# A change to a kernel

A Trainium2 kernel in raw Bass. Each change is traced through the code before it is run; then its result is given, and at the end why.

## The inputs

The reference program's inputs, by name, type and shape:

~~~text
x: float32 [1, 4096, 512]
ctx_1024: float32 [1, 3202, 512]
g_xattn: float32 [1]
g_ffn: float32 [1]
L0_xattn_w_sim: float32 [1536]
L0_xattn_b_sim: float32 [1]
L0_xattn_W_qv: float32 [2048, 512]
L0_xattn_b_qv: float32 [512]
L0_ffn_w_router: float32 [512, 8]
L0_ffn_b_router: float32 [8]
L0_ffn_w1: float32 [8, 512, 2048]
L0_ffn_b1: float32 [8, 2048]
L0_ffn_w2: float32 [8, 2048, 512]
L0_ffn_b2: float32 [8, 512]
~~~

## The kernel

This version passes the check below. Parts that the changes do not touch are left out, as marked.

~~~python
from contextlib import ExitStack
import concourse.bass as bass
from concourse import mybir
ALU = mybir.AluOpType
ACT = mybir.ActivationFunctionType
F32 = mybir.dt.float32
F16 = mybir.dt.float16
I32 = mybir.dt.int32
U32 = mybir.dt.uint32
AX = mybir.AxisListType
RMAX = bass.bass_isa.ReduceOp.max
P = 128
# ... lines 13 to 22 left out
    def __init__(self, eng, sem, call, per, start=0):
        self.eng, self.sem, self.per, self.n = eng, sem, per, 0
# ... lines 25 to 40 left out
def cutter(arena):
    off = [0]
    def take(shape, dtype, at=None):
        n = 1
        for s in shape:
            n *= s
        words = n * (2 if dtype == F16 else 4) // 4
        a = off[0] if at is None else at
        if at is None:
            off[0] += words
        assert a + words <= arena.shape[1], (a + words, arena.shape)
        v = arena[:, a:a + words]
        if dtype != F32:
            v = v.bitcast(dtype)
        names = "abcdef"[:len(shape)]
        if len(shape) > 1:
            v = v.rearrange(f"p ({' '.join(names)}) -> p {' '.join(names)}",
                            **{names[i]: shape[i] for i in range(1, len(shape))})
        return v
    return take, off
class ExpertWeights:
    CH = 8
    SK = 6
    def __init__(self, nc, st, arena, at, w1, b1, w2):
        def sem(name):
            return st.enter_context(nc.semaphore(name))
        self.w1, self.b1, self.w2 = w1, b1, w2
        self.E, self.D, self.F = E, D, F = w1.shape
        self.KD, self.KF = D // P, F // P
        take, _ = cutter(arena[:, at:])
        self.w1s = take([2, self.KD * F], F16)
        self.w2s = None
# ... lines 73 to 75 left out
        self.wp2, self.s1, self.s2, self.inv1, self.inv2, self.hb, self.hp2, self.sh = (
            take([1], F32) for _ in range(8))
        self.en = take([E], F32)
# ... lines 79 to 84 left out
    def load(self, sp, e, second):
        D, F, KF = self.D, self.F, self.KF
        for c in range(4):
            if second:
                src = self.w2[bass.ds(e, 1), c * (F // 4):(c + 1) * (F // 4), :]\
                    .rearrange("o (j p) d -> p (o j) d", p=P)
                dst = self.raw.rearrange("p (j d) -> p j d", d=D)[:, c * (KF // 4):(c + 1) * (KF // 4), :]
            else:
                src = self.w1[bass.ds(e, 1), c * P:(c + 1) * P, :].rearrange("o p f -> (o p) f")
# ... lines 94 to 109 left out
    def scales(self, dve, u, second):
# ... lines 111 to 115 left out
        if second:
            s.step(dve.tensor_scalar(self.s2.bitcast(I32), wp2.bitcast(I32), -1, float((254 + TOP) << 23),
                                     ALU.mult, ALU.add))
            s.link(dve.tensor_scalar(self.inv2, wp2, hp2[:, 0:1], 2.0 ** (-2 * TOP), ALU.mult, ALU.mult))
            s.n += 2
            dve.sem_inc(self.s_step, 2)
        else:
            s.step(dve.tensor_scalar(self.s1.bitcast(I32), wp2.bitcast(I32), -1, float((254 + TOP) << 23),
                                     ALU.mult, ALU.add))
            s.link(dve.scalar_tensor_tensor(out=hb, in0=mw, scalar=float(self.D), in1=self.mb, op0=ALU.mult,
                                            op1=ALU.add))
            s.link(dve.tensor_scalar(hp2.bitcast(I32), hb.bitcast(I32), EXPONENT, None, ALU.bitwise_and))
            dve.tensor_scalar(self.inv1, wp2, 2.0 ** -TOP / LN_SCALE, None, ALU.mult)
            s.link(dve.tensor_scalar(self.sh.bitcast(I32), hp2.bitcast(I32), -1, float((254 + TOP) << 23),
                                     ALU.mult, ALU.add))
    def split(self, second):
        return (self.w2s, self.s2) if second else (self.w1s, self.s1)
    def high_part(self, act, u, c, second):
# ... lines 134 to 137 left out
        act.mul(w[:, 0, c * n:(c + 1) * n], self.raw[:, c * n:(c + 1) * n], sc[:, 0:1]).then_inc(self.s_hi, 1)
# ... lines 139 to 145 left out
class MergeOperands:
    def __init__(self, nc, st, arena, at, NB, w_qv, b_qv, g_x, g_f, w_r, b_r, hc):
        def sem(name):
            return st.enter_context(nc.semaphore(name))
        self.w_qv, self.b_qv, self.g_x, self.g_f, self.w_r, self.b_r, self.hc = w_qv, b_qv, g_x, g_f, w_r, b_r, hc
        self.D = D = w_qv.shape[1]
        self.KD = KD = D // P
        self.FT = FT = 3 * KD
        E = w_r.shape[1]
        take, off = cutter(arena)
        self.Wt = take([FT, 2, D], F16)
        late = take([2 * KD, D], F32)
        self.ft, self.x2 = [None] * 2, [None] * 2
        self.ft[0], self.x2[0] = take([3, 2, KD, 256], F16), take([2, D], F32)
# ... lines 160 to 162 left out
        self.ft[1], self.x2[1] = take([3, 2, KD, 256], F16), take([2, D], F32)
# ... lines 164 to 166 left out
        take, _ = cutter(arena[:, at:])
        self.bqb, self.brb = take([D], F32), take([E], F32)
        self.wr, self.wrs = take([KD, E], F32), take([KD, 2, E], F16)
        self.mx = take([5], F32)
        self.u, self.up2, self.sig, self.rp2, self.rsc = (take([1], F32) for _ in range(5))
        self.sc3 = take([3], F32)
        self.cY, self.cR, self.tx, self.tf, self.rw = (take([1], F32) for _ in range(5))
# ... lines 174 to 182 left out
    def load_feats(self, sp, feats, b, v):
        sp.dma_start_transpose(self.ft[v].rearrange("p f s k i -> p (f s k) i"),
                               feats[bass.ds(b * 256, 256)].rearrange("i f s d -> i (f s d)"))\
            .then_inc(self.f_loaded[v], 16)
    def load_x(self, sp, x, b, v):
        sp.dma_start(self.x2[v], x[bass.ds(b * 256, 256), :].rearrange("(q p) d -> p q d", p=P))\
# ... lines 189 to 195 left out
    def load_weights(self, eng, n):
        part = slice(n * self.KD, (n + 1) * self.KD)
        eng.dma_start(self.W[n], self.w_qv.rearrange("(c p) d -> p c d", p=P)[:, part, :])\
           .then_inc(self.w_loaded[n], 16)
    def sum_part(self, act, n):
# ... lines 201 to 204 left out
        act.activation(self.Wt.rearrange("p c s d -> p (c s d)")[:, 0:size],
# ... lines 206 to 215 left out
    def scales(self, dve):
# ... lines 217 to 220 left out
        s.link(dve.scalar_tensor_tensor(out=t1[:, 0:1], in0=mx[:, 3:4], scalar=32.0, in1=mx[:, 0:1],
                                        op0=ALU.mult, op1=ALU.add))
# ... lines 223 to 228 left out
        s.link(dve.tensor_scalar(sig.bitcast(I32), up2.bitcast(I32), -1, float((254 + TOP) << 23),
                                 ALU.mult, ALU.add))
# ... lines 231 to 234 left out
    def router_scale(self, dve):
# ... lines 236 to 241 left out
        s.link(dve.tensor_scalar(rsc.bitcast(I32), rp2.bitcast(I32), -1, float((254 + TOP) << 23),
                                 ALU.mult, ALU.add))
# ... lines 244 to 253 left out
    def fold_part(self, dve, k):
# ... lines 255 to 258 left out
        s.step(dve.scalar_tensor_tensor(out=self.W[0][:, k, :], in0=self.W[3][:, k, :],
                                        scalar=self.hcn[:, k:k + 1], in1=self.W[0][:, k, :], op0=ALU.mult,
                                        op1=ALU.add))
# ... lines 262 to 272 left out
    def high(self, act, n):
        k = self.ORDER[n]
        act.wait_ge(self.prep, self.scaled if k >= self.KD else self.folded)
        act.mul(self.Wt[:, k, 0, :], self.W[k // self.KD][:, k % self.KD, :], self.sc3[:, k // self.KD:k // self.KD + 1]).then_inc(self.w_hi, 1)
    def merge(self, pe, q, out):
        pe.wait_ge(self.f_loaded[0], 16)
        for n, k in enumerate(self.ORDER):
            pe.wait_ge(self.w_lo, n + 1)
            for s, r in ((0, 0), (0, 1), (1, 0)):
                mm = pe.matmul(out[:, q, :], self.ft[0][:, k // self.KD, s, k % self.KD, q * P:(q + 1) * P],
                               self.Wt[:, k, r, :], start=(n + s + r == 0), stop=(n == self.FT - 1 and s == 1))
        mm.then_inc(self.y_done, 1)
    def low(self, dve, n):
        k = self.ORDER[n]
        dve.wait_ge(self.w_hi, n + 1)
        dve.scalar_tensor_tensor(out=self.Wt[:, k, 1, :], in0=self.W[k // self.KD][:, k % self.KD, :],
                                 scalar=self.sc3[:, k // self.KD:k // self.KD + 1],
                                 in1=self.Wt[:, k, 0, :], op0=ALU.mult, op1=ALU.subtract).then_inc(self.w_lo, 1)
def attention(nc, st, ps, arena, cst, x, ctx, w_sim, b_sim, feats, rows, hc_out, mg):
    D = x.shape[1]
    KD = D // P
    NI, J = x.shape[0], ctx.shape[0]
# ... lines 295 to 312 left out
    take, off = cutter(arena)
    ctxT = take([2 * KD, JT * P], F16)
    qT = take([QT, 2 * KD, P], F16)
    assert off[0] == mg.queries
    qh = take([QT, 2, D], F16)
    eh = take([QT, 2, D], F16)
# ... lines 319 to 322 left out
    S = take([2, J + -J % 4], F32)
    assert off[0] >= mg.end
    at = off[0]
    ctxN = take([JT, 2, D], F16)
    raw = take([JT, D], F32, at + 4 * D)
    at = off[0]
    PT = take([LAST, 2 * TC, P], F16)
    junk = take([CW * TC], F16, at + 4 * D)
    PTl = take([3, P], F16)
    stage = take([2, 2, CW], F16)
    stl = take([3, P], F16)
    xs = take([XR, QT, D], F32)
    feat = take([2, 2, 2, D], F16)
    hq, ehs, tmp, acc = (take([D], F32) for _ in range(4))
    blank = take([rows.shape[1]], F32)
    wmx = take([2], F32)
    bound, qp2, qscale, qrow = (take([1], F32) for _ in range(4))
    ew, ewt = take([U], F32), take([QT], F32)
    csum, gp2, gscale, sinv, pscale = (take([NC], F32) for _ in range(5))
    gmax, gms = take([1], F32), take([1], F32)
    vmax, vp2, vinv, hqs = (take([1], F32) for _ in range(4))
    mxc, ls = take([2, NC], F32), take([2, NC], F32)
    m, neg, R = take([2], F32), take([2], F32), take([2], F32)
# ... lines 346 to 348 left out
    gtop, ngt, f, fw = (take([1], F32) for _ in range(4))
    lneps, warm = take([1], F32), take([1], F32)
    ident, identf, onesf = cst["ident"], cst["identf"], cst["onesf"]
    hc, wtot, cinv_g = hc_out["hc"], hc_out["wtot"], hc_out["ctx_inv"]
    rowbuf = (row0, hq)
    psS = [ps[:, n, :] for n in range(4)]
    psO = [ps[:, 4 + n, :] for n in range(2)]
    psN = [ps[:, 4 + n, 0:NC] for n in range(2)]
    psV = ps[:, 7, 0:P]
    psT = [ps[:, 6 + n, :].bitcast(F16).rearrange("p (k i) -> p k i", i=P) for n in range(2)]
    psQ = ps[:, 3, :].bitcast(F16).rearrange("p (k i) -> p k i", i=P)
    psY_first = ps[:, 2:4, :]
    psX, psH = ps[:, 0, 0:P], ps[:, 1, 0:KD + 1]
    def sem(name):
        return st.enter_context(nc.semaphore(name))
# ... lines 364 to 377 left out
        sem(s) for s in ("qk_done", "scores_ready", "max_done", "m_step", "exp_done", "hi_done", "p_ready",
                         "l_step", "av_done"))
# ... lines 380 to 394 left out
    def xrow(b, q):
        return xs[:, bass.ds(b % XR, 1), q, :].rearrange("p o d -> p (o d)")
    def sync(sp):
        def load_x(b):
# ... lines 399 to 401 left out
            sp.dma_start(xs[:, bass.ds(b % XR, 1)].rearrange("p o q d -> p (o q) d"),
                         x[bass.ds(b * IB, IB), :].rearrange("(q p) d -> p q d", p=P)).then_inc(x_loaded, 16)
# ... lines 404 to 429 left out
        def store_e(b):
            sp.wait_ge(ln_lo, QT * (b + 1))
            apart(sp, sp_passed)
            sp.dma_start(feats[bass.ds(b * IB, IB), 0].rearrange("(q p) s d -> p q (s d)", p=P),
                         eh.rearrange("p q s d -> p q (s d)")).then_inc(e_out, 16)
        def store_f(u, par):
            sp.wait_ge(f_lo, 2 * u + 2)
            apart(sp, sp_passed)
            sp.dma_start(feats[bass.ds(u * P, P), 1:3].rearrange("p f s d -> p (f s d)"),
                         feat[:, par].rearrange("p f s d -> p (f s d)")).then_inc(f_out[par], 16)
        def blank_rows(t, n):
            sp.dma_start(rows.rearrange("(t p) c -> p t c", p=P)[:, bass.ds(t, n), :], bcast(blank, n))\
# ... lines 442 to 519 left out
        with sp.Fori(2, NB - 2) as b:
# ... lines 521 to 528 left out
    def gpsimd(pool):
# ... lines 530 to 540 left out
        pool.iota(blank[:, D:D + 1].bitcast(U32), pattern=[[0, 1]], base=NI, channel_multiplier=0)\
            .then_inc(made, 1)
        mg.reduce_max(pool)
    def vector(dve):
# ... lines 545 to 565 left out
        def norm_weight(b):
            s = Steps(dve, ew_step, b, EK)
            dve.wait_ge(ln_step, LK * (b + 1))
            for q in range(QT):
                if q:
                    s.wait()
                if isinstance(b, int):
                    s.step(dve.tensor_tensor_reduce(out=tmp, in0=xrow(b, q), in1=w1b, scale=1.0, scalar=0.0,
                                                    op0=ALU.mult, op1=ALU.add, accum_out=ewt[:, q:q + 1]))
                else:
                    dve.tensor_tensor(tmp, xrow(b, q), w1b, ALU.mult).then_inc(ew_made, 1)
                    dve.wait_ge(ew_made, QT * (b - 3) + q + 1)
                    s.step(dve.tensor_reduce(ewt[:, q:q + 1], tmp, AX.X, ALU.add))
            s.wait()
            s.step(dve.tensor_scalar(ew[:, bass.ds(b * QT, QT)], ewt, 1 / LN_SCALE, bs[:, 0:1], ALU.mult, ALU.add))
        def query_rows(u, b, q, row, at):
# ... lines 582 to 587 left out
            s.step(dve.scalar_tensor_tensor(out=row, in0=w23b[:, 0, :], scalar=qscale[:, 0:1], in1=row,
                                            op0=ALU.mult, op1=ALU.add))
# ... lines 590 to 592 left out
        def chunk_scale(c):
# ... lines 594 to 596 left out
            s.link(dve.tensor_scalar(p2.bitcast(I32), psN[c % 2][:, c:c + 1].bitcast(I32), 0.5, float(127 << 22),
                                     ALU.mult, ALU.add))
            s.link(dve.tensor_scalar(p2.bitcast(I32), p2.bitcast(I32), EXPONENT, None, ALU.bitwise_and))
            s.step(dve.tensor_scalar(gscale[:, c:c + 1].bitcast(I32), p2.bitcast(I32), -1, float((254 + TOP) << 23),
                                     ALU.mult, ALU.add))
            s.step(dve.tensor_scalar(sinv[:, c:c + 1], p2, qp2[:, 0:1], 2.0 ** (-2 * TOP), ALU.mult, ALU.mult))
        def common_scale():
# ... lines 604 to 606 left out
            s.link(dve.tensor_scalar(gms.bitcast(I32), gmax.bitcast(I32), -1, float((254 + TOP) << 23),
                                     ALU.mult, ALU.add))
# ... lines 609 to 611 left out
        def value_scale():
# ... lines 613 to 615 left out
            s.link(dve.tensor_scalar(vp2.bitcast(I32), vp2.bitcast(I32), 0.5, float(127 << 22), ALU.mult, ALU.add))
            s.link(dve.tensor_scalar(vp2.bitcast(I32), vp2.bitcast(I32), EXPONENT, None, ALU.bitwise_and))
            s.link(dve.tensor_scalar(vinv.bitcast(I32), vp2.bitcast(I32), -1, float(254 << 23), ALU.mult, ALU.add))
# ... lines 619 to 629 left out
        def tail_low():
            low = slice(COPIES[1], COPIES[1] + JR)
# ... lines 632 to 654 left out
        def row_sum(u, par):
            s = Steps(dve, l_step, u, 2)
            dve.wait_ge(exp_done, NC * (u + 1))
            s.link(dve.tensor_reduce(lt, ls[:, par, :], AX.X, ALU.add))
            s.step(dve.reciprocal(R[:, par:par + 1], lt))
        def pool_top(u, b, par):
# ... lines 661 to 664 left out
            s.link(dve.tensor_tensor(tz[:, 1:2], m[:, par:par + 1], ew[:, bass.ds(u, 1)], ALU.add))
            s.link(dve.tensor_tensor(new, tz[:, 0:1], tz[:, 1:2], ALU.max))
            s.step(dve.tensor_scalar(npool, new, -1.0, None, ALU.mult))
        def pool_rows(u, b, q):
# ... lines 669 to 672 left out
            s.step(dve.scalar_tensor_tensor(out=acc, in0=acc, scalar=rw[:, 0:1], in1=tmp, op0=ALU.mult, op1=ALU.add))
            s.step(dve.scalar_tensor_tensor(out=wt, in0=wt, scalar=rw[:, 0:1], in1=rw[:, 1:2], op0=ALU.mult,
                                            op1=ALU.add))
            s.step(dve.tensor_copy(tz[:, 0:1], new))
        def outputs(u, b, q):
# ... lines 678 to 680 left out
            s.link(dve.tensor_scalar(hq, psO[q], R[:, q:q + 1], hqs[:, 0:1], ALU.mult, ALU.mult))
# ... lines 682 to 765 left out
        s.link(dve.scalar_tensor_tensor(out=bound, in0=wmx[:, 1:2], scalar=32.0, in1=wmx[:, 0:1],
                                        op0=ALU.mult, op1=ALU.add))
        s.link(dve.tensor_scalar(bound, bound, TINY, None, ALU.max))
        s.link(dve.tensor_scalar(qp2.bitcast(I32), bound.bitcast(I32), EXPONENT, None, ALU.bitwise_and))
        s.link(dve.tensor_scalar(qscale.bitcast(I32), qp2.bitcast(I32), -1, float((254 + TOP) << 23),
                                 ALU.mult, ALU.add))
# ... lines 772 to 776 left out
        dve.tensor_copy(ident, identf).then_inc(eye, 1)
# ... lines 778 to 844 left out
        with dve.Fori(2, NB - 1) as b:
# ... lines 846 to 857 left out
    def scalar(act):
# ... lines 859 to 1012 left out
        with act.Fori(2, NB - 1) as b:
# ... lines 1014 to 1024 left out
    def tensor(pe):
# ... lines 1026 to 1030 left out
        def turn(j):
# ... lines 1032 to 1034 left out
            for s in range(2):
                for k in range(KD):
                    mm = pe.transpose(psT[j % 2][:, s * KD + k, :], ctxN[:, j, s, k * P:(k + 1) * P], ident)
            mm.then_inc(ct_done, 1)
        def turn_query(q, out):
            pe.wait_ge(row_step, 2 * QT + q + 1)
            for s in range(2):
                for k in range(KD):
                    mm = pe.transpose(out[:, s * KD + k, :], qh[:, q, s, k * P:(k + 1) * P], ident)
            mm.then_inc(q0_done, 1)
# ... lines 1045 to 1051 left out
        def scores(bank, q, c):
            a, z = COLS[c]
            out = psS[bank][:, 0:z - a]
            for k in range(KD):
                for s, r in ((0, 0), (0, 1), (1, 0)):
                    mm = pe.matmul(out, qT[:, q, s * KD + k, :], ctxT[:, r * KD + k, a:z],
                                   start=(k == 0 and s + r == 0), stop=(k == KD - 1 and s == 1))
            mm.then_inc(qk_done, 1)
        def products(u, q, c, first=False):
# ... lines 1061 to 1064 left out
            for j in range(a, z):
                if j == JT - 1:
                    mm = pe.matmul(psO[q], PTl[:, 2, :], ctxN[:, j, 0, :], start=False, stop=True)
                    continue
                for s, r in ((0, 0), (0, 1), (1, 0)):
                    turned = PT[:, c, s * TC + j - a, :] if c < LAST else PTl[:, s, :]
                    mm = pe.matmul(psO[q], turned, ctxN[:, j, r, :], start=(j + s + r == 0), stop=False)
            mm.then_inc(av_done, 1)
# ... lines 1073 to 1099 left out
        sums(3)
        turn(2)
        turn_query(0, psQ)
        turn(3)
        sums(4)
        pe.wait_ge(q0_ready, 1)
        for v in range(2):
            pe.wait_ge(ct_out[v], 2)
        first_scores(0, 0)
        first_scores(0, 1)
        sums(5)
        first_scores(0, 2)
        turn_query(1, psT[0])
        sums(6)
        first_scores(0, 3)
        pe.wait_ge(q0_ready, QT)
        first_scores(1, 0)
        first_scores(0, 4)
        first_scores(1, 1)
        first_scores(0, 5)
        first_scores(0, 6)
        first_scores(1, 2)
        first_scores(1, 3)
        pe.wait_ge(common, 4)
        pe.wait_ge(g_step, GK * NC)
        pe.matmul(psV, vmax.broadcast_to([P, P]), identf, start=True, stop=True).then_inc(v_done, 1)
        first_scores(1, 4)
        first_scores(1, 5)
        first_scores(1, 6)
        half(1, 0, first=True)
        half(1, 1, first=True)
        with pe.Fori(2, NB) as b:
            half(b, 0)
            half(b, 1)
        for i in range(2):
            half(NB, i, last=True)
        pe.wait_ge(scores_ready, NC * U)
        for q in range(QT):
            mg.merge(pe, q, psY_first)
        pe.wait_ge(acc_step, 2 * U)
    return sync, gpsimd, vector, scalar, tensor
def merge_and_route(nc, st, ps, arena, cst, x, feats, rows, x1_out, mg, ew):
    D = x.shape[1]
    KD = D // P
    NI = x.shape[0]
    IB = 256
    NB, QT = NI // IB, IB // P
    E = ew.E
    CAP = rows.shape[0] // E
    NS = E * CAP
    FT = mg.FT
    ROW = rows.shape[1]
    MAXES = {4: 0, 5: 1, 6: 2, 7: 3}
    SCALED = 8
# ... lines 1154 to 1159 stand in the diff
    ft, x2 = mg.ft, mg.x2
    xn = take([QT, D], F32)
    row = [take([QT, ROW], F32) for _ in range(NR)]
    halves = [r.bitcast(F16) for r in row]
    xT = take([QT, 2, KD, P], F16)
    stats, mv = take([QT, 6], F32), take([QT, 2], F32)
    sd, rs, shift = take([QT], F32), take([QT], F32), take([QT], F32)
    lneps = take([1], F32)
    iota8, tok = take([E], F32), take([NI // P], U32)
    lg, lgx, ex = take([QT, E], F32), take([QT, E + 2], F32), take([QT, E + 2], F32)
    lsum, lr = take([QT], F32), take([QT], F32)
    g2 = take([QT, 2], F32)
    m8, ix = take([QT, 8], F32), take([QT, 8], U32)
    ixf, ixc = take([2, QT], F32), take([2, QT], F32)
    oh = take([2, QT, E], F32)
    mask = take([QT, E], F16)
    count = take([E], F32)
    base, pos, ohp = take([QT, E], F32), take([QT, E], F32), take([2, QT, E], F32)
    pk, kp, tot, away = (take([2, QT], F32) for _ in range(4))
    dsti = [take([2, QT], U32) for _ in range(NR)]
    wk, wsum, wi = take([QT, 2], F32), take([QT], F32), take([QT], F32)
    tri, ones = take([P], F16), take([P], F16)
    trif = take([P], F32)
    ident = cst["ident"]
    bqb, brb, wrs, cY, cR, tf = mg.bqb, mg.brb, mg.wrs, mg.cY, mg.cR, mg.tf
    psY, psY_first = [ps[:, 0:2, :], ps[:, 6:8, :]], ps[:, 2:4, :]
    psR = [ps[:, n, :].bitcast(F16).rearrange("p (c i) -> p c i", i=P) for n in (2, 5)]
    psG = ps[:, 3, 0:QT * E].rearrange("p (i e) -> p i e", e=E)
    psK = ps[:, 4, 0:2 * QT * E].rearrange("p (n e) -> p n e", e=E)
    psB = ps[:, 4, 0:P]
    def sem(name):
        return st.enter_context(nc.semaphore(name))
    made, start = sem("made2"), sem("start")
    f_loaded, x_loaded = mg.f_loaded, mg.x_loaded
    x_stored = [sem("x1_stored_0"), sem("x1_stored_1")]
    y_done = mg.y_done
    y_step, sd_done, hi_done, turned, xt_ready, logits, e_done, r_step, counted = (sem(s) for s in (
        "y_step", "sd_done", "row_hi", "turned", "xt_ready", "logits", "e_done", "r_step",
        "counted"))
    sent = [sem(f"sent_{r}") for r in range(NR)]
    sp_passed, dve_passed, bias_last = sem("sp_passed_2"), sem("dve_passed_2"), sem("bias_last")
    YQ = [QT + 1, QT + 3]
    YN = QT + 2 * QT + QT
    YK = YN + 2 + 2 * QT
    YL = 7
    YB = YK * (NB - 1)
    def earlier(b):
        return 16 * 2 * QT * (b // NR)
    R1 = 7 + 2 * QT
    RK = R1 + 20 + QT
    RB = RK * (NB - 1)
    RQ1, RQ = 9, 9 + 21
    def sync(sp):
        sp.dma_start(ew.b1n, ew.b1.rearrange("e (f p) -> (e f) p", p=P)).then_inc(ew.b1_loaded, 16)
        def store(b, v, n):
            sp.wait_ge(y_step, YK * b + YQ[1])
            apart(sp, sp_passed)
            sp.dma_start(x1_out[bass.ds(b * IB, IB), :].rearrange("(q p) d -> p q d", p=P), x2[v])\
# ... lines 1218 to 1221 left out
        with sp.Fori(0, NB // 2 - 1) as n:
# ... lines 1223 to 1235 left out
    def gpsimd(pool):
# ... lines 1237 to 1240 left out
        pool.iota(iota8, pattern=[[1, E]], base=0, channel_multiplier=0,
# ... lines 1242 to 1245 left out
        pool.iota(ew.en, pattern=[[1, E]], base=0, channel_multiplier=0,
# ... lines 1247 to 1249 left out
        def scatter(r, q):
            for k in range(2):
                pool.indirect_dma_start(
                    out=rows, out_offset=bass.IndirectOffsetOnAxis(ap=dsti[r][:, k, q:q + 1], axis=0),
                    in_=row[r][:, q, :], in_offset=None, bounds_check=NS - 1, oob_is_err=False)\
# ... lines 1255 to 1266 left out
    def vector(dve):
        def add_bias(b, v, q):
            s = Steps(dve, y_step, b, YK)
            s.n = q
            s.step(dve.tensor_tensor(x2[v][:, q, :], x2[v][:, q, :], bqb, ALU.add))
        def y_part(b, v, q, first=False):
# ... lines 1273 to 1276 left out
            s.link(dve.scalar_tensor_tensor(out=x2[v][:, q, :], in0=(psY_first if first else psY[v])[:, q, :], scalar=cY[:, 0:1],
                                            in1=x2[v][:, q, :], op0=ALU.mult, op1=ALU.add))
# ... lines 1279 to 1297 left out
        def route_1(base, qs, ready):
# ... lines 1299 to 1301 left out
            s.link(dve.scalar_tensor_tensor(out=lg[:, qs], in0=psG[:, qs], scalar=cR[:, 0:1], in1=bcast(brb, n),
                                            op0=ALU.mult, op1=ALU.add))
# ... lines 1304 to 1310 left out
            s.step(dve.tensor_tensor(lgx[:, qs, 0:E], lg[:, qs], spread(m8[:, qs, 0], E), ALU.subtract))
            s.step(dve.tensor_tensor(lgx[:, qs, E:E + 2], m8[:, qs, 0:2], spread(m8[:, qs, 0], 2), ALU.subtract))
            s.wait()
            s.link(dve.tensor_copy(ixf[:, :, qs], ix[:, qs, 0:2].rearrange("p q k -> p k q")))
            for k in range(2):
                s.step(dve.tensor_tensor(oh[:, k, qs], bcast(iota8, n), spread(ixf[:, k, qs], E), ALU.is_equal))
            s.wait()
            s.step(dve.tensor_tensor(mask[:, qs], oh[:, 0, qs], oh[:, 1, qs], ALU.add))
            return s
        def route_2(s, c, qs, b, exps, passed):
# ... lines 1321 to 1325 left out
            s.link(dve.tensor_reduce(lsum[:, qs], ex[:, qs, 0:E], AX.X, ALU.add))
            s.link(dve.reciprocal(lr[:, qs], lsum[:, qs]))
            s.step(dve.tensor_tensor(g2[:, qs], ex[:, qs, E:E + 2], spread(lr[:, qs], 2), ALU.mult))
            s.step(dve.tensor_scalar(ixc[:, :, qs], ixf[:, :, qs], float(CAP), None, ALU.mult))
# ... lines 1330 to 1332 left out
            s.step(dve.tensor_copy(info[:, :, 0:1].bitcast(U32).rearrange("p q o -> p (q o)"), tok[:, c]))
# ... lines 1334 to 1336 left out
            for q in range(first + 1, last + 1):
                s.link(dve.tensor_tensor(base[:, q, :], base[:, q - 1, :], psK[:, QT + q - 1, :], ALU.add))
            s.step(dve.tensor_tensor(count, base[:, last, :], psK[:, QT + last, :], ALU.add))
            s.link(dve.tensor_tensor(pos[:, qs], psK[:, qs], base[:, qs], ALU.add))
# ... lines 1341 to 1343 left out
            s.link(dve.tensor_reduce(pk[:, :, qs], ohp[:, :, qs], AX.X, ALU.add))
            s.step(dve.tensor_scalar(kp[:, :, qs], pk[:, :, qs], float(CAP), None, ALU.is_lt))
            s.step(dve.tensor_scalar(away[:, :, qs], pk[:, :, qs], float(CAP), FAR, ALU.is_ge, ALU.mult))
            s.link(dve.tensor_tensor(tot[:, :, qs], pk[:, :, qs], ixc[:, :, qs], ALU.add))
            s.step(dve.tensor_tensor(wk[:, qs], kp[:, :, qs].rearrange("p k q -> p q k"), g2[:, qs], ALU.mult))
            s.link(dve.tensor_tensor(dsti[r][:, :, qs], tot[:, :, qs], away[:, :, qs], ALU.add))
            s.link(dve.tensor_tensor(wsum[:, qs], wk[:, qs, 0], wk[:, qs, 1], ALU.add))
# ... lines 1351 to 1355 left out
        def route_1_of(c):
            s = route_1(RK * c, slice(0, QT), c + 1)
            assert s.n == R1
        def route_2_of(c):
            s = Steps(dve, r_step, c, RK)
            s.n = R1
            s = route_2(s, slice(c * QT, (c + 1) * QT), slice(0, QT), c, c + 1, c + 1)
            assert s.n == RK, (s.n, RK)
        def route_1_last(q):
            s = route_1(RB + RQ * q, slice(q, q + 1), NB + q)
            assert s.n == RQ1
        def route_2_last(q):
            s = Steps(dve, r_step, 0, RK, RB + RQ * q)
            s.n = RQ1
            s = route_2(s, slice((NB - 1) * QT + q, (NB - 1) * QT + q + 1), slice(q, q + 1), NB - 1, NB + q, NB + q)
            assert s.n == RQ, (s.n, RQ)
        def rows_last(q):
# ... lines 1373 to 1376 left out
            s.link(dve.scalar_tensor_tensor(out=x2[1][:, q, :], in0=psY[1][:, q, :], scalar=cY[:, 0:1],
                                            in1=x2[1][:, q, :], op0=ALU.mult, op1=ALU.add))
# ... lines 1379 to 1397 left out
        def body(b):
# ... lines 1399 to 1407 left out
            if b == NB - 2:
                dve.wait_ge(x_loaded[1], 16 * (NB // 2))
                for q in range(QT):
                    dve.tensor_tensor(x2[1][:, q, :], x2[1][:, q, :], bqb, ALU.add).then_inc(bias_last, 1)
# ... lines 1412 to 1493 left out
    def tensor(pe):
        def merge(b, v, q, k0, k1, old=True):
            if old and k0 == 0:
                pe.wait_ge(y_step, YK * (b - 2) + YQ[q])
            for k in range(k0, k1):
                for s, r in ((0, 0), (0, 1), (1, 0)):
                    mm = pe.matmul(psY[v][:, q, :], ft[v][:, k // KD, s, k % KD, q * P:(q + 1) * P], Wt[:, k, r, :],
                                   start=(k + s + r == 0), stop=(k == FT - 1 and s == 1))
            if k1 == FT:
                mm.then_inc(y_done, 1)
        def turn_tile(r, q):
            for s in range(2):
                for k in range(KD):
                    mm = pe.transpose(psR[q][:, s * KD + k, :],
                                      halves[r][:, q, s * D + k * P:s * D + (k + 1) * P], ident)
            mm.then_inc(turned, 1)
# ... lines 1510 to 1512 left out
                turn_tile(r, q)
        def router_tile(c, q):
            pe.wait_ge(xt_ready, QT * c + q + 1)
            for k in range(KD):
                for s, r in ((0, 0), (0, 1), (1, 0)):
                    mm = pe.matmul(psG[:, q, :], xT[:, q, s, k, :], wrs[:, k, r, :],
                                   start=(k + s + r == 0), stop=(k == KD - 1 and s == 1))
            return mm
        def router(c):
            for q in range(QT):
                mm = router_tile(c, q)
            mm.then_inc(logits, 1)
        def counts(c):
            pe.wait_ge(r_step, RK * c + R1)
            pe.matmul(psK[:, 0:QT, :], tri, mask, start=True, stop=True)
            pe.matmul(psK[:, QT:2 * QT, :], ones, mask, start=True, stop=True).then_inc(counted, 1)
        def turn_last(q):
            pe.wait_ge(y_step, YB + YL * (q + 1))
            turn_tile((NB - 1) % NR, q)
        def router_last(q):
            router_tile(NB - 1, q).then_inc(logits, 1)
        def counts_last(q):
            pe.wait_ge(r_step, RB + RQ * q + RQ1)
            pe.matmul(psK[:, q, :], tri, mask[:, q], start=True, stop=True)
            pe.matmul(psK[:, QT + q, :], ones, mask[:, q], start=True, stop=True).then_inc(counted, 1)
        def body(b, v, n, r, old=True):
            pe.wait_ge(f_loaded[v], 16 * (n + 1))
            merge(b, v, 0, 0, 6, old)
            if old:
                counts(b - 2)
            merge(b, v, 0, 6, FT, old)
            if not old:
                pe.wait_ge(ew.b1_loaded, 16)
                pe.transpose(psB, ew.b1n, cst["identf"]).then_inc(ew.b1_turned, 1)
            turn_rows(b - 1, r)
            merge(b, v, 1, 0, 6, old)
            router(b - 1)
            merge(b, v, 1, 6, FT, old)
        def last_body():
            b = NB - 1
            pe.wait_ge(f_loaded[1], 16 * (NB // 2))
            merge(b, 1, 0, 0, 5)
            counts(NB - 3)
            merge(b, 1, 0, 5, 9)
            turn_rows(NB - 2, (NB - 2) % NR)
            merge(b, 1, 0, 9, FT)
            router(NB - 2)
            merge(b, 1, 1, 0, 6)
            counts(NB - 2)
            merge(b, 1, 1, 6, 8)
            turn_last(0)
            merge(b, 1, 1, 8, 11)
            router_last(0)
            merge(b, 1, 1, 11, FT)
            counts_last(0)
# ... lines 1568 to 1579 stand in the diff
    CAP = rows.shape[0] // E
    ST = CAP // P
    HALF = CAP // 2
    ROW = rows.shape[1]
    NT = out.shape[0]
    take, off = cutter(arena[:, :EARLY])
    hT = take([KF, 2, CAP], F16)
    XT = take([2, KD, CAP], F16, off[0] + -off[0] % 16)
    off[0] += -off[0] % 16 + KD * CAP
    info = take([ST, 4], F32)
    h32 = [take([CAP], F32) for _ in range(2)]
    w2s = ew.w2s = take([2, KF * D], F16)
    w1s = ew.w1s
# ... lines 1593 to 1621 stand in the diff
        for r in sent:
            sp.wait_ge(r, 16 * rows_sent)
        turn_rows(0)
        load_info(0)
        load_b2(0)
        sp.wait_ge(s_lo, CH)
        ew.load(sp, 0, True)
        with sp.Fori(0, E - 1) as e:
            sp.wait_ge(a_step, AK * e + 5)
            apart(sp, sp_passed)
            load_info(e + 1)
            sp.wait_ge(s_lo, CH * (2 * e + 2))
            ew.load(sp, e + 1, False)
            sp.wait_ge(h_done, KF * (e + 1))
            turn_rows(e + 1)
            sp.wait_ge(s_lo, CH * (2 * e + 3))
            ew.load(sp, e + 1, True)
            sp.wait_ge(o_bias, ST * (e + 1))
# ... lines 1640 to 1646 stand in the diff
                    out=out, out_offset=bass.IndirectOffsetOnAxis(ap=tk[1][:, t:t + 1], axis=0),
                    in_=oa[t % 2], in_offset=None, bounds_check=NT - 1, oob_is_err=False,
                    compute_op=ALU.add).then_inc(added, 16)
                pool.wait_ge(added, 16 * (ST * e + t + 1))
                if t == 1 and more:
                    ew.reduce_max(pool, 2 * e + 2)
        with pool.Fori(0, E - 1) as e:
            ew.reduce_max(pool, 2 * e + 1)
# ... lines 1655 to 1660 stand in the diff
            dve.wait_ge(info_loaded, 16 * e + 16)
            s.step(dve.tensor_copy(tk[0], info[:, :, 0:1].bitcast(U32).rearrange("p t o -> p (t o)")))
            s.step(dve.tensor_scalar(eq, info[:, :, 3], en[:, bass.ds(e, 1)], None, ALU.is_equal))
            s.link(dve.tensor_tensor(da, info[:, :, 1], info[:, :, 2], ALU.subtract))
            s.link(dve.tensor_tensor(da, da, eq, ALU.mult))
            s.link(dve.tensor_tensor(al[0], da, info[:, :, 2], ALU.add))
        def keep_weights(e):
            s = Steps(dve, a_step, e, AK)
            s.n = 5
            s.step(dve.tensor_copy(al[1], al[0]))
            s.step(dve.tensor_copy(tk[1], tk[0]))
        def layer_1(e, first=False):
            for f in range(KF):
                n = e * KF + f
                if f == 14 and not first:
                    dve.wait_ge(added, 16 * ST * e)
                    keep_weights(e)
                if f < 4:
                    ew.max_part(dve, 2 * e + 1, f)
                if f == 5:
                    ew.scales(dve, 2 * e + 1, True)
                if 6 <= f < 6 + CH:
                    ew.low_part(dve, 2 * e + 1, f - 6, True)
                dve.wait_ge(h_hi, n + 1)
# ... lines 1685 to 1691 stand in the diff
                if t >= 2:
                    dve.wait_ge(o_scaled, n - 1)
                dve.wait_ge(o_done, n + 1)
                dve.scalar_tensor_tensor(out=o32[t % 2], in0=psO[:, t % 2, :], scalar=inv2[:, 0:1], in1=b2b,
                                         op0=ALU.mult, op1=ALU.add).then_inc(o_bias, 1)
                if more:
                    if t < 2:
                        ew.max_part(dve, 2 * e + 2, 2 * t)
                        ew.max_part(dve, 2 * e + 2, 2 * t + 1)
                    if t == 2:
                        ew.scales(dve, 2 * e + 2, False)
                    if t in (2, 3):
                        for c in range(4):
                            ew.low_part(dve, 2 * e + 2, 4 * (t - 2) + c, False)
        weights_of(0)
        keep_weights(0)
        layer_1(0, first=True)
        with dve.Fori(0, E - 1) as e:
# ... lines 1710 to 1716 stand in the diff
                n = e * KF + f
                act.wait_ge(h_done, n + 1)
                if f == 0:
                    act.wait_ge(s_step, SK * (2 * e + 1))
                if f >= 2:
                    act.wait_ge(h_lo, n - 1)
                act.activation(h32[f % 2].rearrange("p (h i) -> p h i", h=2), psH[:, f % 2], ACT.Gelu,
                               bias=b1T[:, bass.ds(n, 1)], scale=inv1[:, 0:1]).then_inc(g_done, 1)
                act.wait_ge(g_done, n + 1)
                act.mul(hT[:, f, 0, :], h32[f % 2], sh[:, 0:1]).then_inc(h_hi, 1)
# ... lines 1727 to 1733 stand in the diff
                        ew.high_part(act, 2 * e + 2, 4 * (t - 2) + c, False)
                act.wait_ge(o_bias, n + 1)
                if t >= 2:
                    act.wait_ge(added, 16 * (n - 1))
                act.mul(oa[t % 2], o32[t % 2], al[1][:, t:t + 1]).then_inc(o_scaled, 1)
        with act.Fori(0, E - 1) as e:
            layer_1(e)
# ... lines 1741 to 1746 stand in the diff
            for f in range(KF):
                n = e * KF + f
# ... lines 1749 to 1765 stand in the diff
                for f in range(KF):
                    if t == 0:
                        pe.wait_ge(h_lo, e * KF + f + 1)
                    for s, r in ((0, 0), (0, 1), (1, 0)):
                        mm = pe.matmul(psO[:, t % 2, :], hT[:, f, s, t * P:(t + 1) * P],
# ... lines 1771 to 1779 stand in the diff
    NI, D = x.shape
    E = w_r.shape[1]
    CAP = max(1, int(1.25 * NI / E))
    ROW = D + 4
    with ExitStack() as st:
        def sbuf(name, shape, dtype):
            return st.enter_context(nc.sbuf_tensor(name, shape, dtype))[:]
        arena = sbuf("arena", [P, 52400], F32)
        cst = {"ident": sbuf("ident", [P, P], F16), "identf": sbuf("identf", [P, P], F32),
               "onesf": sbuf("onesf", [P, P], F32)}
        pooled = sbuf("pooled", [P, 8], F32)
        hc = {"hc": pooled[:, 0:4], "wtot": pooled[:, 4:5], "ctx_inv": pooled[:, 5:6]}
        ps = st.enter_context(nc.psum_tensor("ps", [P, 8, 512], F32))
        feats = nc.dram_tensor("feats", [NI, 3, 2, D], F16, kind="Internal").ap()
        rows = nc.dram_tensor("rows", [E * CAP, ROW], F32, kind="Internal").ap()
        mg = MergeOperands(nc, st, arena, SMALL, NI // 256, w_qv, b_qv, g_x, g_f, w_r, b_r, hc)
        sp_1, pool_1, dve_1, act_1, pe_1 = attention(nc, st, ps, arena[:, :SMALL], cst, x, ctx, w_sim, b_sim, feats,
                                                    rows, hc, mg)
        ew = ExpertWeights(nc, st, arena, EARLY, w1, b1, w2)
        sp_2, pool_2, dve_2, act_2, pe_2, sent = merge_and_route(nc, st, ps, arena, cst, x, feats, rows, out, mg, ew)
        sp_3, pool_3, dve_3, act_3, pe_3 = experts(nc, st, ps, arena, cst, ew, b2, rows, out,
                                                  sent, 2 * (NI // P) // len(sent))
        block = st.enter_context(nc.Block())
        @block.sync
        def _(sp):
            sp_1(sp)
            sp_2(sp)
            sp_3(sp)
        @block.gpsimd
        def _(pool):
            pool_1(pool)
            pool_2(pool)
            pool_3(pool)
        @block.vector
        def _(dve):
            dve_1(dve)
            dve_2(dve)
            dve_3(dve)
        @block.scalar
        def _(act):
            act_1(act)
            act_2(act)
            act_3(act)
        @block.tensor
        def _(pe):
            pe_1(pe)
            pe_2(pe)
            pe_3(pe)
_INS = ['x', 'ctx_1024', 'g_xattn', 'g_ffn', 'L0_xattn_w_sim', 'L0_xattn_b_sim', 'L0_xattn_W_qv', 'L0_xattn_b_qv',
        'L0_ffn_w_router', 'L0_ffn_b_router', 'L0_ffn_w1', 'L0_ffn_b1', 'L0_ffn_w2', 'L0_ffn_b2']
def kernel(**inputs):
    import numpy as np
    import concourse.bacc as bacc
    from concourse.bass_utils import run_bass_kernel_spmd
# ... lines 1834 to 1843 left out
~~~

## The check

Each version is built for the chip and then run in the instruction-level simulator with its race detector on. The run must end, and the outputs must be finite and agree with the reference within bounds. A version can fail by a data race, a semaphore race, a deadlock, NaN or inf, wrong values, a read of memory that it has not written, or a refusal by the build. The simulator fills memory that was never written with NaN and refuses most reads of bytes that still belong to an earlier tile.

## Change 1, to the kernel above

~~~diff
--- before.py
+++ after.py
@@ -1154,6 +1154,7 @@
     SPLITS = {9: (0, 1), 10: (2, 3), 11: (4, 5), 12: (6, 7)}
     assert ew.CH == 8
     NR = 4
+    RUNS = 36
     FAR = 8192.0
     take, _ = cutter(arena[:, mg.end:EARLY])
     Wt = mg.Wt
@@ -1568,12 +1569,16 @@
             turn_last(1)
             router_last(1)
             counts_last(1)
+        def keep_running():
+            for _ in range(RUNS):
+                pe.matmul(psY[1][:, 0, :], ident, Wt[:, 0, 0, :], start=True, stop=True)
         body(1, 1, 0, 0, old=False)
         with pe.Fori(0, (NB - 4) // NR) as m:
             for i in range(NR):
                 body(NR * m + 2 + i, i % 2, 2 * m + 1 + i // 2, (1 + i) % NR)
         body(NB - 2, 0, NB // 2 - 1, (NB - 3) % NR)
         last_body()
+        keep_running()
     return sync, gpsimd, vector, scalar, tensor, sent
 def experts(nc, st, ps, arena, cst, ew, b2, rows, out, sent, rows_sent):
     E, D, F, KD, KF, CH, SK = ew.E, ew.D, ew.F, ew.KD, ew.KF, ew.CH, ew.SK
@@ -1593,29 +1598,31 @@
     b2b = take([D], F32)
     o32 = [take([D], F32) for _ in range(2)]
     oa = [take([D], F32) for _ in range(2)]
-    eq, da = take([ST], F32), take([ST], F32)
+    eq, da, ali, tkl = take([ST], F32), take([ST], F32), take([ST], F32), take([2], U32)
     al, tk = [take([ST], F32) for _ in range(2)], [take([ST], U32) for _ in range(2)]
     b1T, en, inv1, inv2, sh, s_step, s_lo = ew.b1T, ew.en, ew.inv1, ew.inv2, ew.sh, ew.s_step, ew.s_lo
     psH = ps[:, 0:4, 0:HALF].rearrange("p (v h) i -> p v h i", h=2)
     psO = ps[:, 4:6, :]
     def sem(name):
         return st.enter_context(nc.semaphore(name))
-    info_loaded, a_step = sem("info_loaded"), sem("a_step")
-    xt_loaded = [sem(f"xt_loaded_{h}") for h in range(2)]
+    info_loaded, a_step, last_made = sem("info_loaded"), sem("a_step"), sem("last_made")
+    xt_loaded = [[sem(f"xt_loaded_{h}_{r}") for r in range(2)] for h in range(2)]
     h_done, g_done, h_hi, h_lo = (sem(s) for s in ("h_done", "g_done", "h_hi", "h_lo"))
     o_done, o_bias, o_scaled, added, b2_loaded = (sem(s) for s in (
         "o_done", "o_bias", "o_scaled", "added", "b2_loaded"))
     sp_passed = sem("sp_passed_3")
     AK = 7
+    TL = ST - 1
     def sync(sp):
         def load_info(e):
             sp.dma_start(info, rows[bass.ds(e * CAP, CAP), D:D + 4].rearrange("(t p) c -> p t c", p=P))\
                 .then_inc(info_loaded, 16)
         def turn_rows(e):
             for h in range(2):
-                sp.dma_start_transpose(XT.rearrange("p s k c -> p (s k) c")[:, :, h * HALF:(h + 1) * HALF],
-                                       rows[bass.ds(e * CAP + h * HALF, HALF), 0:D].bitcast(F16))\
-                    .then_inc(xt_loaded[h], 16)
+                for r in range(2):
+                    sp.dma_start_transpose(XT[:, r, :, h * HALF:(h + 1) * HALF],
+                                           rows[bass.ds(e * CAP + h * HALF, HALF), r * D // 2:(r + 1) * D // 2].bitcast(F16))\
+                        .then_inc(xt_loaded[h][r], 16)
         def load_b2(e):
             sp.dma_start(b2b, b2[bass.ds(e, 1), :].partition_broadcast(P).rearrange("p o d -> p (o d)"))\
                 .then_inc(b2_loaded, 16)
@@ -1640,7 +1647,7 @@
             load_b2(e + 1)
     def gpsimd(pool):
         def add_rows(e, more=True):
-            for t in range(ST):
+            for t in range(ST if more else TL):
                 pool.wait_ge(o_scaled, ST * e + t + 1)
                 apart(pool, ew.pool_passed)
                 pool.indirect_dma_start(
@@ -1655,6 +1662,16 @@
             add_rows(e)
         ew.reduce_max(pool, 2 * E - 1)
         add_rows(E - 1, more=False)
+        pool.wait_ge(last_made, 4)
+        for c in range(2):
+            cols = slice(c * D // 2, (c + 1) * D // 2)
+            pool.wait_ge(o_scaled, ST * E + c)
+            pool.indirect_dma_start(
+                out=out.rearrange("n (c d) -> (n c) d", c=2),
+                out_offset=bass.IndirectOffsetOnAxis(ap=tkl[:, c:c + 1], axis=0),
+                in_=oa[TL % 2][:, cols], in_offset=None, bounds_check=2 * NT - 1, oob_is_err=False,
+                compute_op=ALU.add).then_inc(added, 16)
+        pool.wait_ge(added, 16 * (ST * E + 1))
     def vector(dve):
         def weights_of(e):
             s = Steps(dve, a_step, e, AK)
@@ -1685,7 +1702,7 @@
                 dve.scalar_tensor_tensor(out=hT[:, f, 1, :], in0=h32[f % 2], scalar=sh[:, 0:1],
                                          in1=hT[:, f, 0, :], op0=ALU.mult, op1=ALU.subtract).then_inc(h_lo, 1)
         def layer_2(e, more=True):
-            for t in range(ST):
+            for t in range(ST if more else TL):
                 n = e * ST + t
                 if t == 0:
                     dve.wait_ge(b2_loaded, 16 * (e + 1))
@@ -1710,7 +1727,17 @@
             layer_2(e)
             weights_of(e + 1)
             layer_1(e + 1)
+        dve.tensor_scalar(ali, al[1], inv2[:, 0:1], None, ALU.mult).then_inc(last_made, 1)
+        for c in range(2):
+            dve.tensor_scalar(tkl[:, c:c + 1], tk[1][:, TL:TL + 1], 2.0, float(c), ALU.mult, ALU.add)               .then_inc(last_made, 1)
         layer_2(E - 1, more=False)
+        dve.wait_ge(last_made, 4)
+        dve.wait_ge(added, 16 * (ST * E - 2))
+        for c in range(2):
+            cols = slice(c * D // 2, (c + 1) * D // 2)
+            dve.wait_ge(o_done, ST * E + c)
+            dve.scalar_tensor_tensor(out=oa[TL % 2][:, cols], in0=psO[:, TL % 2, cols], scalar=ali[:, TL:TL + 1],
+                                     in1=o32[TL % 2][:, cols], op0=ALU.mult, op1=ALU.add).then_inc(o_scaled, 1)
     def scalar(act):
         def layer_1(e):
             for f in range(KF):
@@ -1727,7 +1754,7 @@
                 if 5 <= f < 5 + CH:
                     ew.high_part(act, 2 * e + 1, f - 5, True)
         def layer_2(e, more=True):
-            for t in range(ST):
+            for t in range(ST if more else TL):
                 n = e * ST + t
                 if more and t in (2, 3):
                     for c in range(4):
@@ -1741,6 +1768,8 @@
             layer_2(e)
         layer_1(E - 1)
         layer_2(E - 1, more=False)
+        act.wait_ge(o_scaled, ST * E - 2)
+        act.mul(o32[TL % 2], b2b, al[1][:, TL:TL + 1]).then_inc(last_made, 1)
     def tensor(pe):
         def layer_1(e):
             pe.wait_ge(s_lo, CH * (2 * e + 1))
@@ -1749,17 +1778,17 @@
                 if f >= 2:
                     pe.wait_ge(g_done, n - 1)
                 for h in range(2):
-                    if f == 0:
-                        pe.wait_ge(xt_loaded[h], 16 * (e + 1))
-                    for k in range(KD):
-                        for s, r in ((0, 0), (0, 1), (1, 0)):
+                    for s, r in ((0, 0), (1, 0), (0, 1)):
+                        if f == 0 and s == 0:
+                            pe.wait_ge(xt_loaded[h][r], 16 * (e + 1))
+                        for k in range(KD):
                             mm = pe.matmul(psH[:, f % 2, h, :], w1s[:, s, k * F + f * P:k * F + (f + 1) * P],
                                            XT[:, r, k, h * HALF:(h + 1) * HALF],
-                                           start=(k + s + r == 0), stop=(k == KD - 1 and s == 1))
+                                           start=(k + s + r == 0), stop=(k == KD - 1 and r == 1))
                 mm.then_inc(h_done, 1)
-        def layer_2(e):
+        def layer_2(e, tiles):
             pe.wait_ge(s_lo, CH * (2 * e + 2))
-            for t in range(ST):
+            for t in range(tiles):
                 n = e * ST + t
                 if t >= 2:
                     pe.wait_ge(o_bias, n - 1)
@@ -1771,9 +1800,23 @@
                                        w2s[:, r, f * D:(f + 1) * D],
                                        start=(f + s + r == 0), stop=(f == KF - 1 and s == 1))
                 mm.then_inc(o_done, 1)
-        with pe.Fori(0, E) as e:
+        def last_tile():
+            t, n = ST - 1, ST * E - 1
+            pe.wait_ge(o_bias, n - 1)
+            for c in range(2):
+                cols = slice(c * D // 2, (c + 1) * D // 2)
+                for f in range(KF):
+                    for s, r in ((0, 0), (0, 1), (1, 0)):
+                        mm = pe.matmul(psO[:, t % 2, cols], hT[:, f, s, t * P:(t + 1) * P],
+                                       w2s[:, r, f * D + cols.start:f * D + cols.stop],
+                                       start=(f + s + r == 0), stop=(f == KF - 1 and s == 1))
+                mm.then_inc(o_done, 1)
+        with pe.Fori(0, E - 1) as e:
             layer_1(e)
-            layer_2(e)
+            layer_2(e, ST)
+        layer_1(E - 1)
+        layer_2(E - 1, ST - 1)
+        last_tile()
     return sync, gpsimd, vector, scalar, tensor
 def gated_layer(nc, x, ctx, g_x, g_f, w_sim, b_sim, w_qv, b_qv, w_r, b_r, w1, b1, w2, b2, out):
     x, ctx, out = (a.rearrange("o n d -> (o n) d") for a in (x, ctx, out))
~~~

### Trace

1. The diff in order.
- `RUNS = 36` and `keep_running()`: 36 matmuls into `psY[1][:, 0, :]` (bank 6), reading `ident` and `Wt[:, 0, 0, :]`.
- `ali` and `tkl` are cut from the arena. Semaphore `last_made` is new, `xt_loaded` becomes 2x2, and `TL = ST - 1`.
- `turn_rows`: each transpose is split by `r`.
- Pool: `add_rows(E-1)` stops before tile `TL`, then two half-width scatter-adds follow.
- DVE: it writes `ali` and `tkl`, runs a shorter `layer_2`, then two half-width finishes into `oa[TL % 2]`.
- ACT: a shorter `layer_2`, then `o32[TL % 2] = b2b * al[1]`.
- PE: layer 1 changes loop order, the last expert is peeled, and `last_tile` computes two column halves of one bank.

2. Sizes. Four chunks of P rows give D = 512 and KD = 4. `f == 14` and `6 <= f < 6 + CH` fit KF = 16. `iota8` and the top-8 buffers suggest E = 8. If NI = 4096, then CAP = 640, ST = 5, HALF = 320 and TL = 4. These last sizes are inferred. With them, `psO[:, TL % 2]` is bank 4, and `oa[0]`, `o32[0]` are used.

3. Can `keep_running` overwrite bank 6 before DVE has read it? `turn_last(0)` waits `y_step >= YB + YL`, after the row's `s.link` that reads `psY[1][:, 0]`. `turn_last(1)` waits for twice YL. Both precede the new matmuls on PE. `Wt` occupies words 0..6143 and `hT` words 0..10239, so they overlap. ACT first writes `hT` after `h_done`, incremented by a later PE matmul, and the Trainium skill's TensorE page states that matmuls complete in program order. `XT` and `w2s` lie above word 10240, clear of `Wt`. No conflict here.

4. Transposes. For r = 0 the source is fp32 columns 0:256, for r = 1 columns 256:512, each 512 fp16 columns. The old source of 1024 fp16 columns ordered (s k) gives the same placement into `XT[:, r]`. A destination starts at r*5120 + h*640 bytes past XT, a multiple of 32. There are 320 rows, a multiple of 16, and every transpose is issued from SP. Each semaphore gets 16 per expert, and `turn_rows(e+1)` still waits `h_done >= KF*(e+1)`. This is sound.

5. Layer 1 order is (0,0), (1,0), (0,1) over (s, r), with k inside. At f = 0, r = 0 is waited for at the first pair and r = 1 at the third. `start` is true only for s = r = k = 0. `stop` is true only at the third pair, k = 3. The same twelve products are summed in a separate bank per h.

6. Last-tile counts. n = 39. `o_bias >= 38` covers n = 37, the last user of bank 4. `o_done` is 39 after t = 3, then 40 and 41; DVE waits 40 and 41. DVE waits `added >= 608`, that is 38 scatters, which covers n = 37, the last reader of `oa[0]`. ACT waits `o_scaled >= 38`, covering its own read of `o32[0]` at n = 37, then writes `o32[0]`. `last_made` totals 3 from DVE and 1 from ACT. Pool waits `o_scaled` 40 and 41. ACT's 39th increment precedes its `last_made` increment in a FIFO engine, and DVE's pair follows `last_made >= 4`. Final `added` is 16*(39+2) = 656 = 16*41. The counts agree.

7. Values. `psO*inv2*al + b2b*al` equals the old `(psO*inv2 + b2b)*al`. Index 2*token + c addresses half c of the row. A blank token NI gives at least 2*NI, past `2*NT-1`, and is dropped. The two scatter-adds touch disjoint columns, so their overlap in time loses nothing.

8. Does DVE know that `al[1]` and `tk[1]` have landed when it reads them for `ali` and `tkl`? They are written by `keep_weights(7)` at f = 14 through `s.step(...)`. The `Steps` body is left out, but its uses (`s.wait()` after `s.step`, and dependent operations straight after `s.link`) show that `step` only increments. After it, DVE waits `h_hi` for f = 14 and f = 15. ACT at f = 15 has waited `h_lo >= n-1`, which reaches f = 13, before `keep_weights`. PE at f = 15 waits `g_done >= n-1`, also f = 13. No semaphore chain carries the copies back to DVE, and no `a_step` wait is printed between them and `dve.tensor_scalar(ali, al[1], ...)`. Two `hT` operations lie in between. The Trainium skill's VectorE page says the drain alone does not make a same-engine read-after-write safe, though one intervening operation removed staleness on silicon. A detector that works by semaphores could report this read. Values would likely be right.

9. Is bank 4 quiet while DVE reads its first half? PE issues 48 matmuls on `psO[:, 0, 0:256]`, increments `o_done` to 40, then at once 48 more on `psO[:, 0, 256:512]`. `last_tile` has only one wait, `o_bias >= n - 1`, before both halves. DVE passes `dve.wait_ge(o_done, 40)` and reads `psO[:, 0, 0:256]` on all 128 partitions. Its other conditions, `last_made >= 4` and `added >= 608`, do not depend on the second half. DVE's read of bank 4 can thus run during PE's writes to bank 4, same quadrants.

10. Do the disjoint columns help? One bank holds 512 fp32 columns, so both halves share it. The Trainium skill's PSUM page says a TensorE write and a VectorE read collide per bank and quadrant even on disjoint columns, with an error and wrong data read. The second half's `start=True` clears only bits, so the first half's stored sums survive; the fault is the simultaneous access. Other same-bank pairs in the printed code are kept apart: `counts_last(0)` waits for `route_1_last(0)` before `router_last(1)` writes `psG`.

11. Remaining places. `ali` and `tkl` are written before use under `last_made >= 4`. They add 7 words of arena and three semaphores; neither total can be formed from the printed lines. The operands suit their engines: Pool touches no PSUM, and DVE takes one PSUM tensor.

12. Weighing. No deadlock, unwritten read or value error was found. The unordered reads of `al[1]` and `tk[1]` come first in the program, and the bank-4 overlap in `last_tile` follows. Both are data races, and the bank overlap follows from the schedule, because nothing delays PE's second half. The forecast is a race report, most firmly as the bank conflict between PE and DVE. The remaining doubt is whether the detector judges PSUM by bank and same-engine reads by semaphore.

Verdict before the run: it fails with a data race (chance of passing: 27 in 100).

### Result

The version failed with a data race.

~~~text
RaceCondition: Single-core race (core 0)
READ(arena) without proper synchronization with prior op WRITE(arena) which is DVE instruction #2690, but this READ is only synchronized with DVE instructions through #2689.
Prior Instruction I-4118 : DVE TensorCopy wait:S[added]>=R[DVE_tmp_4115] out=[dt.float32@arena_set+24874:[[52400, 128], [1, 5]]] in=[dt.float32@arena_set+24869:[[52400, 128], [1, 5]]]  update:S[a_step]++1
Current Instruction I-4128 : DVE TensorScalarPtr out=[dt.float32@arena_set+24862:[[52400, 128], [1, 5]]] in=[dt.float32@arena_set+24874:[[52400, 128], [1, 5]], dt.float32@arena_set+46650:[[52400, 128], [1, 1]]] op0=AluOpType.mult reverse0=False op1=AluOpType.bypass reverse1=False apply_transpose=False is_tensor_scalar_addr=False is_scalar_tensor_tensor=False is_tensor_tensor_scan=False negate_second_output=False  update:S[last_made]++1
~~~

## Trying a fix

Step 8 found it: I-4118, DVE #2690, is `keep_weights`' copy into `al[1]`; I-4128 reads it for `ali`, synchronised only through #2689. `tkl` reads `tk[1]` likewise. Both need `a_step` at `AK * E`. Step 9's bank overlap is mended too, by giving the halves different banks.

~~~diff
--- before.py
+++ after.py
@@ -1728,4 +1728,5 @@
             weights_of(e + 1)
             layer_1(e + 1)
+        dve.wait_ge(a_step, AK * E)
         dve.tensor_scalar(ali, al[1], inv2[:, 0:1], None, ALU.mult).then_inc(last_made, 1)
         for c in range(2):
@@ -1737,5 +1738,5 @@
             cols = slice(c * D // 2, (c + 1) * D // 2)
             dve.wait_ge(o_done, ST * E + c)
-            dve.scalar_tensor_tensor(out=oa[TL % 2][:, cols], in0=psO[:, TL % 2, cols], scalar=ali[:, TL:TL + 1],
+            dve.scalar_tensor_tensor(out=oa[TL % 2][:, cols], in0=psO[:, (TL + c) % 2, cols], scalar=ali[:, TL:TL + 1],
                                      in1=o32[TL % 2][:, cols], op0=ALU.mult, op1=ALU.add).then_inc(o_scaled, 1)
     def scalar(act):
@@ -1803,10 +1804,10 @@
         def last_tile():
             t, n = ST - 1, ST * E - 1
-            pe.wait_ge(o_bias, n - 1)
             for c in range(2):
+                pe.wait_ge(o_bias, n - 1 + c)
                 cols = slice(c * D // 2, (c + 1) * D // 2)
                 for f in range(KF):
                     for s, r in ((0, 0), (0, 1), (1, 0)):
-                        mm = pe.matmul(psO[:, t % 2, cols], hT[:, f, s, t * P:(t + 1) * P],
+                        mm = pe.matmul(psO[:, (t + c) % 2, cols], hT[:, f, s, t * P:(t + 1) * P],
                                        w2s[:, r, f * D + cols.start:f * D + cols.stop],
                                        start=(f + s + r == 0), stop=(f == KF - 1 and s == 1))
~~~

Each expert adds 5 and then 2 to `a_step`, so `AK * E` covers both last copies and is reachable. The second half now uses the other bank after `o_bias >= ST * E - 1`, which DVE's shortened `layer_2` supplies without needing the last tile, so no deadlock arises. No space or semaphore is added. The remaining risk is the two final scatter-adds: their columns are disjoint, but the detector may treat both as accesses to all of `out`. Chance of passing: 77 in 100.

The patched version passed the check.

The pass confirms that the `a_step` wait removes the reported race. No run tested the bank hunks alone, so they are not proven by it, and the patched version was not run on a chip. The patch cures the fault and keeps the two column halves and both scatter-adds. It gives up one freedom: PE's second half now waits until DVE has read tile 3. The overlapping scatter-adds, named as a risk, drew no report.

## Why change 1 failed

The deciding rule comes from the message: program order on DVE does not order this read. Before the change, the printed reader was ACT, behind an `o_bias` wait on a later DVE instruction. The Trainium skill's VectorE page measured one intervening operation removing the stale read. Three lie between here, the `tk[1]` copy and two `hT` writes, so this pair likely reads correctly on a chip; not run.

The trace in hindsight. Step 8 decided it, with the missing `a_step` wait and the chain ending at `f = 13`. Step 12 leaned most firmly on the bank conflict, while the run reported the `al[1]` read.

Step 2's inferred ST = 5 is settled by the count of 5 in the message. Step 8 guessed from its uses that `step` only increments; the message, with `S[a_step]++1` and no `a_step` wait, bears that out. Its doubt about a detector that works by semaphores is settled as well.

Steps 9 and 10 named a second fault, which the first run stopped before showing. The patched version does not have it: its halves go to banks 4 and 5, and the second waits for DVE's read of tile 3. Whether the detector would have reported the overlap stays open. By the Trainium skill's PSUM page it would harm a chip; not run.

To carry over. When a change adds a DVE read of a value that only other engines read before, look for an explicit drain or a wait that covers the increment of the DVE write itself or of a later DVE compute instruction; round trips through ACT may reach only an earlier DVE instruction. When one PSUM bank is finished in column halves, check that the reader of one half is kept apart from the writes to the other.
